# Quantised cross product with residual, then a masked codebook feed-forward layer

A Trainium2 kernel in raw Bass, and a series of changes to it. Each change is traced through the code, then its result is given.

The kernel walks sixteen tiles of 128 rows. Each tile is normalised, quantised and transposed, multiplied by a quantised context held in `r_big`, added to its input as `x1`, then normalised again and transposed into a high and a low F16 part in `r_xT`. The sync queue streams inputs and context in, and spills `x1` and `r_xT` to DRAM; a score matmul against centroid columns gives token and column masks through a normalised softmax. A second phase reloads the spills, multiplies the transposed one by weights that the tensor engine builds from codebooks and one-hot codes, and adds the masked result to `x1`. Several buffers are reused under new names in that phase, and every order between engines and copies comes from counted semaphores.

## The inputs

The reference program's inputs, by name, type and shape:

~~~text
x: float32 [2, 1024, 2048]
ctx_4096: float32 [2, 2048, 2048]
L0_xattn_x1_scale: float32 [1]
L0_xattn_x1_zp: float32 [1]
L0_xattn_x2_scale: float32 [1]
L0_xattn_x2_zp: float32 [1]
L0_ffn_codebooks: float32 [32, 128, 64]
L0_ffn_bias: float32 [2048]
L0_ffn_ln_weight: float32 [32]
L0_ffn_codes: int32 [32, 2048]
L0_ffn_centroids: int32 [32, 32]
~~~

## The kernel

This version passes the check below.

~~~python
from contextlib import ExitStack
import numpy as np
import concourse.bass as bass
from concourse import mybir
ALU = mybir.AluOpType
ACT = mybir.ActivationFunctionType
AX = mybir.AxisListType
F32 = mybir.dt.float32
F16 = mybir.dt.float16
U8 = mybir.dt.uint8
I32 = mybir.dt.int32
P = 128
NB = 512
EPS = 1e-5
X_SCALE = 256.0
W_TOP = 2.0 ** 14
TINY = 2.0 ** -100
def wait(engine, semaphore, value):
    if not (isinstance(value, int) and value <= 0):
        engine.wait_ge(semaphore, value)
class Tile:
    def __init__(self, t, half=None, odd=None):
        self.t = t
        self.half = t // 2 if half is None else half
        self.odd = t % 2 if odd is None else odd
def xattn_ffn(nc, x, ctx, s1, z1, s2, z2, codebooks, bias, lnw, codes, centroids, out):
    B, S, D = x.shape
    K, N = ctx.shape[1], ctx.shape[2]
    C, J, SUB = codebooks.shape
    O = codes.shape[1]
    NCL = centroids.shape[1]
    T = B * S // P
    TB = T // B
    KP = K // (2 * P)
    KT = D // P
    OB = O // NB
    G = KT // 4
    assert (T, TB, KP, KT, OB, N, D, K, J, SUB, C) == (16, 8, 8, 16, 4, 2048, 2048, 2048, P, 64, 32)
    x_v = x.rearrange("b s d -> (b s) d").rearrange("(t p) d -> t p d", p=P)
    out_v = out.rearrange("b s d -> (b s) d").rearrange("(t p) d -> t p d", p=P)
    ctx_v = [ctx[b].rearrange("(k p e) (h n) -> k h p e n", p=P, e=2, h=2) for b in range(B)]
    x1_dram = nc.dram_tensor("x1_spill", [T, P, D], F32).ap()
    xT_dram = nc.dram_tensor("x2T_spill", [T + 1, P, D], F32).ap()
    codes_dram = nc.dram_tensor("codes_u8", [OB, C, NB], U8).ap()
    cent_dram = nc.dram_tensor("centroids_u8", [C, NCL], U8).ap()
    with ExitStack() as es:
        def sb(name, shape, dt):
            return es.enter_context(nc.sbuf_tensor(name, shape, dt))
        def sem(name):
            return es.enter_context(nc.semaphore(name))
        r_big = sb("r_big", [P, 3 * KT * 2 * NB], F16)
        r_x = sb("r_x", [P, 2 * D], F32)
        r_x1 = sb("r_x1", [P, D], F32)
        r_x2 = sb("r_x2", [P, D], F32)
        r_xT = sb("r_xT", [P, 2 * D], F16)
        r_ctx = sb("r_ctx", [P, 2 * 2 * N // 2], F32)
        r_q1T = sb("r_q1T", [P, 2 * K], F16)
        w0 = sb("w0", [P, KT, 2, NB], F16)
        q1 = sb("q1", [P, K], U8)
        cbh = sb("cbh", [P, C, SUB], F16)
        cbl = sb("cbl", [P, C, SUB], F16)
        id16 = sb("id16", [P, P], F16)
        id32 = sb("id32", [P, P], F32)
        cw = sb("cw", [P, KT, 2 * NCL], F16)
        scores = sb("scores", [P, T, NCL], F32)
        score_lo = sb("score_lo", [P, NCL], F32)
        tmask = sb("tmask", [P, T], F32)
        cmask = sb("cmask", [P, NCL], F32)
        lnw_b = sb("lnw_b", [P, NCL], F32)
        stats1 = sb("stats1", [P, 4, 6], F32)
        stats2 = sb("stats2", [P, 4, 6], F32)
        sv = sb("sv", [P, 32], F32)
        q2 = r_big[:, 0:KP * 2 * N].rearrange("p (k e n) -> p k e n", k=KP, e=2)
        c8 = r_big[:, KP * 2 * N:].bitcast(U8).rearrange("p (k e n) -> p k e n", k=KP, e=2)
        codes0 = r_big[:, 6 * 2 * N:8 * 2 * N].bitcast(U8)[:, 0:C * NB]
        xt = [r_x[:, 0:D], r_x[:, D:2 * D]]
        x1 = r_x1[:, :]
        x2 = r_x2[:, :]
        xT = r_xT[:, :].rearrange("p (v k t) -> p v k t", v=2, k=KT)
        stage = [r_ctx[:, h * N:(h + 1) * N].rearrange("p (e n) -> p e n", e=2) for h in range(2)]
        q1T = [r_q1T[:, h * K:(h + 1) * K] for h in range(2)]
        cb32 = r_x1[:, :].rearrange("p (c s) -> p c s", c=C)
        codes32 = r_xT[0:C, :].bitcast(I32)
        cent32 = r_ctx[0:C, 0:NCL].bitcast(I32)
        codes8 = r_q1T[0:C, K:K + O // 2].bitcast(U8)
        cent8 = stats2[0:C, :, :].rearrange("p a b -> p (a b)").bitcast(U8)[:, 0:NCL]
        cent8_b = scores[:, :, :].rearrange("p a b -> p (a b)").bitcast(U8)[:, 0:C * NCL]
        cent_hot = r_q1T[:, K + O // 2:K + O // 2 + C * NCL]
        hot0 = [r_x2[:, h * NB:(h + 1) * NB].bitcast(F16) for h in range(2)]
        w123 = r_big[:, :].rearrange("p (w n) -> p w n", n=2 * NB)
        xo = [r_x[:, h * 3 * NB:(h + 1) * 3 * NB] for h in range(2)]
        y_u = r_x[:, 6 * NB:7 * NB]
        y_v = r_x[:, 7 * NB:8 * NB]
        bias_b = r_x1[:, :]
        xTin = [r_ctx[:, h * D:(h + 1) * D].bitcast(F16).rearrange("p (v k t) -> p v k t", v=2, k=KT)
                for h in range(2)]
        hot = [r_q1T[:, h * 2 * NB:(h + 1) * 2 * NB] for h in range(2)]
        code_g = [r_xT[:, h * D:(h + 1) * D].bitcast(U8) for h in range(2)]
        sm = [r_x2[:, h * T * NCL:(h + 1) * T * NCL].rearrange("p (t k) -> p t k", t=T) for h in range(3)]
        sm_col = [r_x2[:, 3 * T * NCL + h * T:3 * T * NCL + (h + 1) * T] for h in range(4)]
        def col(i, n=1):
            return sv[:, i:i + n]
        s1_c, s2_c, z1_c, z2_c = col(0), col(1), col(2), col(3)
        rs, ss, nz1, nz2 = col(4, 2), col(6), col(7), col(8)
        rs_pm, xs_pm = col(9, 2), col(11, 2)
        eps_c, mhalf, lane = col(13), col(14), col(15)
        wmax, wscale, winv = col(16), col(17), col(18)
        mv1, mv2 = col(19, 2), col(21, 2)
        v1, r1, ab1 = col(23), col(24), col(25, 3)
        v2, r2, ab2 = col(28), col(29), sb("ab2", [P, 3], F32)[:, :]
        t1, fence = col(30), col(31)
        wpow = sb("wpow", [P, 2], F32)
        half_c = sb("half_c", [P, T], F32)
        ps = es.enter_context(nc.psum_tensor("ps", [P, 8, NB], F32))
        q_ps = ps[:, 4, :].bitcast(F16).rearrange("p (k t) -> p k t", k=KP)
        x_ps = [ps[:, 5, :], ps[:, 6, :]]
        s_ps = ps[:, 7, :]
        cw_ps = ps[:, 0:2, :].rearrange("p a b -> p (a b)").rearrange("p (k n) -> p k n", k=KT)
        w_ps = [ps[:, 4:6, :], ps[:, 6:8, :]]
        consts_loaded = sem("consts_loaded")
        cb_loaded = sem("cb_loaded")
        codes_loaded = sem("codes_loaded")
        cent_loaded = sem("cent_loaded")
        codes8_ready = sem("codes8_ready")
        cent8_ready = sem("cent8_ready")
        codes_stored = sem("codes_stored")
        cent_stored = sem("cent_stored")
        codes0_loaded = sem("codes0_loaded")
        cent_b_loaded = sem("cent_b_loaded")
        pool_consts = sem("pool_consts")
        ids_cleared = sem("ids_cleared")
        id32_ready = sem("id32_ready")
        id16_ready = sem("id16_ready")
        scalars = sem("scalars_ready")
        w_abs = sem("w_absmax")
        w_all = sem("w_absmax_all")
        w_scaled = sem("w_scale_steps")
        cbh_ready = sem("cbh_ready")
        cbl_ready = sem("cbl_ready")
        cent_hot_ready = sem("cent_hot_ready")
        cw_done = sem("cw_done")
        cw_ready = sem("cw_ready")
        hot0_ready = sem("hot0_ready")
        w0_built = sem("w0_built")
        w0_dve = sem("w0_drained_dve")
        w0_act = sem("w0_drained_act")
        x_loaded = [sem("x_loaded_even"), sem("x_loaded_odd")]
        ctx_loaded = [sem("ctx_loaded_left"), sem("ctx_loaded_right")]
        c8_ready = sem("c8_ready")
        q2_act = sem("q2_by_act")
        q2_dve = sem("q2_by_dve")
        q2_used = sem("q2_used")
        st1_done = sem("stats1_done")
        mv1_ready = sem("mv1_ready")
        ln1_var, ln1_rstd, ln1_scale, ln1_prod, ln1_ready = [
            sem(f"ln1_{n}") for n in ("var", "rstd", "scale", "prod", "ready")]
        st2_done = sem("stats2_done")
        mv2_ready = sem("mv2_ready")
        ln2_var, ln2_rstd, ln2_scale, ln2_ready = [sem(f"ln2_{n}") for n in ("var", "rstd", "scale", "ready")]
        q1_ready = sem("q1_ready")
        q1_turned = sem("q1_turned")
        q1T_ready = sem("q1T_ready")
        main_done = sem("main_done")
        x1_written = sem("x1_written")
        x1_stored = sem("x1_stored")
        x2_ready = sem("x2_ready")
        x2_turned = sem("x2_turned")
        hi_ready = sem("hi_ready")
        lo_ready = sem("lo_ready")
        xT_stored = sem("xT_stored")
        score_done = sem("score_done")
        score_lo_out = sem("score_lo_out")
        score_kept = sem("score_kept")
        soft = sem("softmax_steps")
        soft_var = sem("softmax_var")
        soft_rstd = sem("softmax_rstd")
        soft_shifted = sem("softmax_shifted")
        soft_exp = sem("softmax_exp")
        masks_part = sem("masks_part")
        masks_ready = sem("masks_ready")
        bias_loaded = sem("bias_loaded")
        group_loaded = [sem("code_group_even"), sem("code_group_odd")]
        hot_ready = sem("hot_ready")
        w_built = sem("w_built")
        w_drained = sem("w_drained")
        xT_loaded = [sem("xT_loaded_even"), sem("xT_loaded_odd")]
        xo_loaded = [sem("xo_loaded_even"), sem("xo_loaded_odd")]
        y_done = sem("y_done")
        y_biased = sem("y_biased")
        y_masked = sem("y_masked")
        out_ready = sem("out_ready")
        out_stored = [sem("out_stored_even"), sem("out_stored_odd")]
        block = es.enter_context(nc.Block())
        CHUNKS = [[0, 1, 2], [3, 4, 5], [6, 7, 8], [9, 10, 11], [12, 13], [14, 15], [], []]
        def q2_by_dve(k, h):
            return h == 0 or k >= 6
        def walk(engine, tile, first, last):
            pairs = (last - first + 1) // 2
            with engine.Fori(0, pairs) as i:
                tile(Tile(i * 2 + first, i + first // 2, first % 2))
                tile(Tile(i * 2 + (first + 1), i + (first + 1) // 2, (first + 1) % 2))
        @block.sync
        def _(sp):
            def load_x(t, n):
                return sp.dma_start(xt[t.odd], x_v[t.t]).then_inc(x_loaded[t.odd], 16)
            def load_ctx(b, k, h):
                wait(sp, c8_ready, (b * KP + k - 1) * 2 + h + 1)
                sp.dma_start(stage[h], ctx_v[b][k, h]).then_inc(ctx_loaded[h], 16)
            load_x(Tile(0), 0)
            for c, src in ((s1_c, s1), (s2_c, s2), (z1_c, z1), (z2_c, z2), (lnw_b[:, :], lnw)):
                sp.dma_start(c, src.partition_broadcast(P)).then_inc(consts_loaded, 16)
            sp.dma_start(codes32, codes).then_inc(codes_loaded, 16)
            sp.dma_start(cent32, centroids).then_inc(cent_loaded, 16)
            sp.dma_start(cb32, codebooks.rearrange("c j s -> j c s")).then_inc(cb_loaded, 16)
            sp.wait_ge(codes8_ready, 1)
            sp.dma_start(codes_dram.rearrange("b c n -> c b n"),
                         codes8.rearrange("c (b n) -> c b n", b=OB)).then_inc(codes_stored, 16)
            sp.wait_ge(cent8_ready, 1)
            sp.dma_start(cent_dram, cent8).then_inc(cent_stored, 16)
            load_ctx(0, 0, 0)
            load_ctx(0, 0, 1)
            sp.wait_ge(cent_stored, 16)
            sp.dma_start(cent8_b, cent_dram.rearrange("c k -> (c k)").partition_broadcast(P)).then_inc(cent_b_loaded, 16)
            sp.wait_ge(codes_stored, 16)
            sp.dma_start(codes0, codes_dram[0].rearrange("c n -> (c n)").partition_broadcast(P)).then_inc(codes0_loaded, 16)
            for k in range(1, KP):
                load_ctx(0, k, 0)
                load_ctx(0, k, 1)
                if k == 3:
                    load_x(Tile(1), 0)
            def tile(t, more_ctx=False, more_x=True):
                if more_ctx:
                    load_ctx(1, t.t, 0)
                    load_ctx(1, t.t, 1)
                if not (isinstance(t.t, int) and t.t == 0):
                    store_xT(t, -1)
                sp.wait_ge(x1_written, t.t * 4 + 4)
                sp.dma_start(x1_dram[t.t], x1).then_inc(x1_stored, 16)
                if more_x:
                    load_x(Tile(t.t + 2, t.half + 1, t.odd), 0)
            def store_xT(t, d):
                sp.wait_ge(lo_ready, (t.t + d) * 4 + 4)
                sp.dma_start(xT_dram[t.t + (d + 1)], r_xT[:, :].bitcast(F32)).then_inc(xT_stored, 16)
            tile(Tile(0), more_ctx=True)
            walk(sp, lambda t: tile(t, more_ctx=True), 1, 6)
            tile(Tile(7), more_ctx=True)
            tile(Tile(8))
            walk(sp, lambda t: tile(t), 9, 12)
            tile(Tile(13))
            tile(Tile(14), more_x=False)
            tile(Tile(15), more_x=False)
            sp.wait_ge(xT_stored, 16 * 15)
            sp.dma_start(r_ctx[:, 0:D], xT_dram[1]).then_inc(xT_loaded[0], 16)
            store_xT(Tile(15), 0)
            sp.wait_ge(x1_stored, 16 * T)
            sp.wait_ge(x2_ready, T)
            sp.dma_start(bias_b, bias.partition_broadcast(P)).then_inc(bias_loaded, 16)
            sp.wait_ge(xT_stored, 16 * T)
            sp.wait_ge(score_done, T)
            def step2(t, n_use, blocks, group=None, first=False, prev=True):
                w = len(blocks) * NB
                if group is not None:
                    wait(sp, hot_ready, (group - 1) * 4)
                    sp.dma_start(code_g[t.odd], codes_dram.rearrange("b (g c) n -> (b g) (c n)", c=8)[group + 4]
                                 .partition_broadcast(P)).then_inc(group_loaded[t.odd], 16)
                if not first:
                    wait(sp, y_done, n_use[0])
                    sp.dma_start(r_ctx[:, t.odd * D:(t.odd + 1) * D], xT_dram[t.t + 1]).then_inc(xT_loaded[t.odd], 16)
                wait(sp, out_stored[t.odd], n_use[1])
                sp.dma_start(xo[t.odd][:, 0:w], x1_dram[t.t][:, blocks[0] * NB:(blocks[-1] + 1) * NB]).then_inc(xo_loaded[t.odd], 16)
            def store(t, n_out, blocks):
                for n, ob in enumerate(blocks):
                    sp.wait_ge(out_ready, n_out + n + 1)
                    sp.dma_start(out_v[t.t][:, ob * NB:(ob + 1) * NB], xo[t.odd][:, n * NB:(n + 1) * NB]).then_inc(out_stored[t.odd], 16)
            step2(Tile(0), (0, 0), [0], group=0, first=True)
            step2(Tile(1), (0, 0), [0], group=1)
            store(Tile(0), 0, [0])
            for t in (2, 3):
                step2(Tile(t), (t - 1, 16 * (t // 2)), [0], group=t)
                store(Tile(t - 1), t - 1, [0])
            with sp.Fori(0, 2) as i:
                for j in range(4):
                    t = Tile(i * 4 + (4 + j), i * 2 + (4 + j) // 2, j % 2)
                    step2(t, (t.t - 1, t.half * 16), [0], group=t.t)
                    store(Tile(t.t - 1, 0, 1 - t.odd), t.t - 1, [0])
            with sp.Fori(0, 2) as i:
                for j in range(2):
                    t = Tile(i * 2 + (12 + j), i + (12 + j) // 2, j % 2)
                    step2(t, (t.t - 1, t.half * 16), [0])
                    store(Tile(t.t - 1, 0, 1 - t.odd), t.t - 1, [0])
            blocks = [1, 2, 3]
            step2(Tile(0), (T - 1, 16 * 8), blocks)
            store(Tile(15), 15, [0])
            step2(Tile(1), (T, 16 * 8), blocks)
            store(Tile(0), T, blocks)
            with sp.Fori(0, 7) as i:
                for j in range(2):
                    t = Tile(i * 2 + (2 + j), i + 1, j)
                    step2(t, (t.t * 3 + (T - 3), t.half * 48 + 128), blocks)
                    store(Tile(t.t - 1, 0, 1 - t.odd), t.t * 3 + (T - 3), blocks)
            store(Tile(15), T + 45, blocks)
            for s in out_stored:
                sp.wait_ge(s, 16 * 8 * 4)
        @block.gpsimd
        def _(pool):
            nc.gpsimd.memset(id32[:, :], 0.0).then_inc(ids_cleared, 1)
            nc.gpsimd.memset(eps_c, EPS)
            nc.gpsimd.memset(mhalf, -0.5)
            nc.gpsimd.memset(half_c[:, :], -0.5)
            nc.gpsimd.memset(xs_pm[:, 0:1], X_SCALE)
            nc.gpsimd.memset(xs_pm[:, 1:2], -X_SCALE)
            nc.gpsimd.iota(lane, [[0, 1]], base=0, channel_multiplier=1,
                           allow_small_or_imprecise_dtypes=True).then_inc(pool_consts, 1)
            pool.wait_ge(ids_cleared, 1)
            nc.gpsimd.affine_select(out=id32[:, :], in_=id32[:, :], compare_op=ALU.not_equal, fill=1.0, base=0,
                                    pattern=[[-1, P]], channel_multiplier=1).then_inc(id32_ready, 1)
            pool.wait_ge(pool_consts, 1)
            def ln1(t):
                pool.wait_ge(mv1_ready, t.t + 1)
                nc.gpsimd.tensor_tensor(v1, mv1[:, 1:2], eps_c, ALU.add).then_inc(ln1_var, 1)
                pool.wait_ge(ln1_var, t.t + 1)
                nc.gpsimd.tensor_tensor(r1, v1, mhalf, ALU.pow).then_inc(ln1_rstd, 1)
                pool.wait_ge(ln1_rstd, t.t + 1)
                wait(pool, q1_ready, t.t)
                nc.gpsimd.tensor_tensor(ab1[:, 0:2], r1.to_broadcast([P, 2]), rs_pm, ALU.mult).then_inc(ln1_scale, 1)
                pool.wait_ge(ln1_scale, t.t + 1)
                nc.gpsimd.tensor_tensor(t1, mv1[:, 0:1], ab1[:, 1:2], ALU.mult).then_inc(ln1_prod, 1)
                pool.wait_ge(ln1_prod, t.t + 1)
                nc.gpsimd.tensor_tensor(ab1[:, 2:3], t1, z1_c, ALU.add).then_inc(ln1_ready, 1)
            def ln2(t):
                pool.wait_ge(mv2_ready, t.t + 1)
                nc.gpsimd.tensor_tensor(v2, mv2[:, 1:2], eps_c, ALU.add).then_inc(ln2_var, 1)
                pool.wait_ge(ln2_var, t.t + 1)
                nc.gpsimd.tensor_tensor(r2, v2, mhalf, ALU.pow).then_inc(ln2_rstd, 1)
                pool.wait_ge(ln2_rstd, t.t + 1)
                wait(pool, x2_ready, t.t)
                nc.gpsimd.tensor_tensor(ab2[:, 0:2], r2.to_broadcast([P, 2]), xs_pm, ALU.mult).then_inc(ln2_scale, 1)
                pool.wait_ge(ln2_scale, t.t + 1)
                nc.gpsimd.tensor_tensor(ab2[:, 2:3], mv2[:, 0:1], ab2[:, 1:2], ALU.mult).then_inc(ln2_ready, 1)
            pool.wait_ge(scalars, 4)
            ln1(Tile(0))
            pool.wait_ge(w_abs, 1)
            nc.gpsimd.partition_all_reduce(wmax, wpow[:, 0:1], P, bass.bass_isa.ReduceOp.max).then_inc(w_all, 1)
            def tile(t):
                ln1(Tile(t.t + 1))
                ln2(t)
            ln1(Tile(1))
            ln2(Tile(0))
            walk(pool, tile, 1, 6)
            tile(Tile(7))
            tile(Tile(8))
            walk(pool, tile, 9, 14)
            ln2(Tile(15))
            pool.wait_ge(soft_var, 1)
            nc.gpsimd.tensor_tensor(sm_col[2], sm_col[1], half_c[:, :], ALU.pow).then_inc(soft_rstd, 1)
            pool.wait_ge(masks_part, 1)
            nc.gpsimd.partition_all_reduce(cmask[:, :], lnw_b[:, :], P, bass.bass_isa.ReduceOp.max).then_inc(masks_ready, 1)
        @block.scalar
        def _(act):
            def quantise(t):
                act.wait_ge(x_loaded[t.odd], t.half * 16 + 16)
                act.wait_ge(ln1_ready, t.t + 1)
                wait(act, q1_turned, t.t)
                nc.scalar.activation(q1[:, :], xt[t.odd], ACT.Identity, bias=ab1[:, 2:3],
                                     scale=ab1[:, 0:1]).then_inc(q1_ready, 1)
            def drain_q1T(t):
                act.wait_ge(q1_turned, t.t + 1)
                wait(act, main_done, t.t * 4 - 4)
                nc.scalar.activation(q1T[t.odd], ps[:, 4, :].bitcast(U8), ACT.Identity, bias=nz1).then_inc(q1T_ready, 1)
            def normalise(t):
                act.wait_ge(ln2_ready, t.t + 1)
                wait(act, x2_turned, t.t * 4)
                nc.scalar.activation(x2, x1, ACT.Identity, bias=ab2[:, 2:3], scale=ab2[:, 0:1]).then_inc(x2_ready, 1)
            def drain_hi(t, g):
                act.wait_ge(x2_turned, t.t * 4 + (g + 1))
                if g == 0:
                    wait(act, score_done, t.t)
                    wait(act, xT_stored, t.t * 16)
                nc.scalar.activation(xT[:, 0, 4 * g:4 * g + 4, :], x_ps[g % 2].rearrange("p (k t) -> p k t", k=4),
                                     ACT.Copy).then_inc(hi_ready, 1)
            def widen(b, k, h):
                act.wait_ge(c8_ready, (b * KP + k) * 2 + h + 1)
                if b == 0 and k == 6 and h == 0:
                    act.wait_ge(hot0_ready, KT)
                if b == 1:
                    act.wait_ge(main_done, 4 * TB) if k == KP - 1 else act.wait_ge(q2_used, k + 1)
                cols = slice(h * N // 2, (h + 1) * N // 2)
                nc.scalar.activation(q2[:, k, :, cols], c8[:, k, :, cols], ACT.Identity, bias=nz2).then_inc(q2_act, 1)
            act.wait_ge(id32_ready, 1)
            nc.scalar.activation(id16[:, :], id32[:, :], ACT.Copy).then_inc(id16_ready, 1)
            act.wait_ge(scalars, 4)
            quantise(Tile(0))
            act.wait_ge(cbl_ready, 1)
            drain_q1T(Tile(0))
            act.wait_ge(cw_done, 1)
            nc.scalar.activation(cw[:, :, :], cw_ps, ACT.Copy).then_inc(cw_ready, 1)
            for k in range(KP):
                widen(0, k, 0)
                widen(0, k, 1)
                for w in CHUNKS[k]:
                    if w % 2:
                        act.wait_ge(w0_built, w + 1)
                        nc.scalar.activation(w0[:, w, :, :], w_ps[1], ACT.Copy).then_inc(w0_act, 1)
                if k == 5:
                    quantise(Tile(1))
                if k == 6:
                    act.wait_ge(codes_stored, 16)
                    act.wait_ge(cw_done, 1)
                    drain_q1T(Tile(1))
            def tile(t, last=False):
                before = Tile(t.t - 1, None if isinstance(t.t, int) else 0, 1 - t.odd)
                normalise(before)
                drain_hi(before, 0)
                drain_hi(before, 1)
                if not last:
                    quantise(Tile(t.t + 1, t.half + t.odd, 1 - t.odd))
                drain_hi(before, 2)
                drain_hi(before, 3)
                if not last:
                    drain_q1T(Tile(t.t + 1, t.half + t.odd, 1 - t.odd))
            walk(act, tile, 1, 6)
            mine = [(k, h) for k in range(KP) for h in range(2) if not q2_by_dve(k, h)]
            normalise(Tile(6))
            widen(1, *mine[0])
            drain_hi(Tile(6), 0)
            drain_hi(Tile(6), 1)
            widen(1, *mine[1])
            quantise(Tile(8))
            widen(1, *mine[2])
            drain_hi(Tile(6), 2)
            drain_hi(Tile(6), 3)
            widen(1, *mine[3])
            drain_q1T(Tile(8))
            widen(1, *mine[4])
            widen(1, *mine[5])
            tile(Tile(8))
            walk(act, tile, 9, 14)
            tile(Tile(15), last=True)
            normalise(Tile(15))
            for g in range(G):
                drain_hi(Tile(15), g)
            act.wait_ge(soft_shifted, 1)
            nc.scalar.activation(sm[0], sm[1], ACT.Exp).then_inc(soft_exp, 1)
        @block.tensor
        def _(pe):
            def turn_q1(t):
                pe.wait_ge(q1_ready, t.t + 1)
                wait(pe, q1T_ready, t.t)
                pairs = q1[:, :].bitcast(F16)
                for k in range(KP):
                    mm = pe.transpose(q_ps[:, k, :], pairs[:, k * P:(k + 1) * P], id16[:, :])
                mm.then_inc(q1_turned, 1)
            def turn_x2(t, g):
                if g == 0:
                    pe.wait_ge(x2_ready, t.t + 1)
                if g >= 2:
                    pe.wait_ge(lo_ready, t.t * 4 + (g - 1))
                for k in range(4):
                    mm = pe.transpose(x_ps[g % 2][:, k * P:(k + 1) * P],
                                      x2[:, (4 * g + k) * P:(4 * g + k + 1) * P], id32[:, :])
                mm.then_inc(x2_turned, 1)
            def score(t):
                pe.wait_ge(lo_ready, t.t * 4 + 4)
                wait(pe, score_kept, t.t)
                for k in range(KT):
                    pe.matmul(s_ps[:, 0:2 * NCL], xT[:, 0, k, :], cw[:, k, :], start=(k == 0), stop=False)
                for k in range(KT):
                    mm = pe.matmul(s_ps[:, 0:NCL], xT[:, 1, k, :], cw[:, k, 0:NCL], start=False, stop=(k == KT - 1))
                mm.then_inc(score_done, 1)
            def product(t, k, e, n):
                lhs = q1T[t.odd].rearrange("p (k t e) -> p k t e", k=KP, e=2)
                return pe.matmul(ps[:, n, :], lhs[:, k, :, e], q2[:, k, e, n * NB:(n + 1) * NB],
                                 start=(k == 0 and e == 0), stop=(k == KP - 1 and e == 1))
            def tile(t, last=False):
                before = Tile(t.t - 1, 0, 1 - t.odd)
                pe.wait_ge(q1T_ready, t.t + 1)
                for n in range(4):
                    wait(pe, x1_written, t.t * 4 + (n - 3))
                    for k in range(KP):
                        if n == 3 and k == KP // 2 and not last:
                            turn_q1(Tile(t.t + 1, 0, 1 - t.odd))
                        for e in range(2):
                            mm = product(t, k, e, n)
                    mm.then_inc(main_done, 1)
                    if n == 1:
                        turn_x2(before, 0)
                        turn_x2(before, 1)
                    if n == 2:
                        turn_x2(before, 2)
                        turn_x2(before, 3)
                score(before)
            def tile_by_pairs(t, between, ready):
                pe.wait_ge(q1T_ready, t.t + 1)
                for k in range(KP):
                    between(k)
                    for h in range(2):
                        ready(k, h)
                        for e in range(2):
                            for n in (2 * h, 2 * h + 1):
                                if k == 0 and e == 0:
                                    wait(pe, x1_written, t.t * 4 + (n - 3))
                                mm = product(t, k, e, n)
                                if k == KP - 1 and e == 1:
                                    mm.then_inc(main_done, 1)
                    if t.t == TB - 1 and k < KP - 1:
                        mm.then_inc(q2_used, 1)
            def build(w, c, banks, one_hot, signal):
                for v, cb in ((0, cbh), (1, cbl)):
                    for e in range(2):
                        mm = pe.matmul(banks[e * SUB:(e + 1) * SUB, v, :], cb[:, 2 * c + e, :],
                                       one_hot[:, e * NB:(e + 1) * NB], start=True, stop=True)
                mm.then_inc(signal, 1)
            pe.wait_ge(id16_ready, 1)
            turn_q1(Tile(0))
            pe.wait_ge(cbh_ready, 1)
            pe.wait_ge(cbl_ready, 1)
            pe.wait_ge(cent_hot_ready, 1)
            for k in range(KT):
                for v, cb in ((0, cbh), (1, cbl)):
                    for e in range(2):
                        mm = pe.matmul(cw_ps[e * SUB:(e + 1) * SUB, k, v * NCL:(v + 1) * NCL], cb[:, 2 * k + e, :],
                                       cent_hot[:, (2 * k + e) * NCL:(2 * k + e + 1) * NCL], start=True, stop=True,
                                       skip_group_check=True)
            mm.then_inc(cw_done, 1)
            def between_0(k):
                for w in CHUNKS[k]:
                    pe.wait_ge(hot0_ready, w + 1)
                    if w == 0:
                        pe.wait_ge(q1T_ready, 1)
                    if w >= 2:
                        pe.wait_ge(w0_act if w % 2 else w0_dve, w // 2)
                    build(w, w, w_ps[w % 2], hot0[w % 2], w0_built)
                if k == 0:
                    pe.wait_ge(cw_ready, 1)
                if k == KP - 1:
                    pe.wait_ge(w0_dve, KT // 2)
                    pe.wait_ge(w0_act, KT // 2)
                    turn_q1(Tile(1))
            tile_by_pairs(Tile(0), between_0, lambda k, h: pe.wait_ge(q2_act, 2 * k + h + 1))
            walk(pe, tile, 1, 6)
            def between_7(k):
                if k == 4:
                    turn_x2(Tile(6), 0)
                    turn_x2(Tile(6), 1)
                if k == 6:
                    turn_x2(Tile(6), 2)
                    turn_x2(Tile(6), 3)
                if k == 7:
                    turn_q1(Tile(8))
            tile_by_pairs(Tile(7), between_7, lambda k, h: None)
            score(Tile(6))
            def between_8(k):
                if k == 4:
                    turn_x2(Tile(7), 0)
                    turn_x2(Tile(7), 1)
                if k == 6:
                    turn_x2(Tile(7), 2)
                    turn_x2(Tile(7), 3)
                if k == 7:
                    turn_q1(Tile(9))
            def ready_8(k, h):
                all_ = [(a, b) for a in range(k + 1) for b in range(2) if (a, b) <= (k, h)]
                if q2_by_dve(k, h):
                    pe.wait_ge(q2_dve, sum(q2_by_dve(*a) for a in all_))
                else:
                    pe.wait_ge(q2_act, 2 * KP + sum(not q2_by_dve(*a) for a in all_))
            tile_by_pairs(Tile(8), between_8, ready_8)
            score(Tile(7))
            walk(pe, tile, 9, 14)
            tile(Tile(15), last=True)
            for g in range(G):
                turn_x2(Tile(15), g)
            score(Tile(15))
            def y_block(xin, w, bank, before_k=None):
                for k in range(KT):
                    if before_k is not None:
                        before_k(k)
                    pe.matmul(ps[:, bank, :], xin[:, 0, k, :], w(k, 0), start=(k == 0), stop=False)
                    pe.matmul(ps[:, bank, :], xin[:, 0, k, :], w(k, 1), start=False, stop=False)
                    mm = pe.matmul(ps[:, bank, :], xin[:, 1, k, :], w(k, 0), start=False, stop=(k == KT - 1))
                mm.then_inc(y_done, 1)
            pe.wait_ge(x1_written, 4 * T)
            pe.wait_ge(score_kept, T)
            with pe.Fori(0, 3) as i:
                for j in range(4):
                    t = Tile(i * 4 + j, i * 2 + j // 2, j % 2)
                    pe.wait_ge(xT_loaded[t.odd], t.half * 16 + 16)
                    pe.wait_ge(y_biased, t.t)
                    def between(k, i=i, j=j):
                        if k < 6 or k % 3:
                            return
                        c = k // 3 - 2
                        pe.wait_ge(hot_ready, i * 16 + (4 * j + c + 1))
                        pe.wait_ge(w_drained, i * 16 + (4 * j + c + 1))
                        build(None, 4 * j + c, w_ps[c % 2], hot[c % 2], w_built)
                    y_block(xTin[t.odd], lambda k, v: w0[:, k, v, :], t.odd, between)
            with pe.Fori(0, 2) as i:
                for j in range(2):
                    pe.wait_ge(xT_loaded[j], i * 16 + 16 * 7)
                    pe.wait_ge(y_biased, i * 2 + (12 + j))
                    y_block(xTin[j], lambda k, v: w0[:, k, v, :], j)
            pe.wait_ge(w_drained, 2 + 3 * KT)
            with pe.Fori(0, T // 2) as i:
                for j in range(2):
                    pe.wait_ge(xT_loaded[j], i * 16 + 16 * 9)
                    for n in range(3):
                        m = 3 * j + n
                        pe.wait_ge(y_biased, i * 6 + (T + m))
                        y_block(xTin[j], lambda k, v, n=n: w123[:, n * KT + k, v * NB:(v + 1) * NB], m % 2)
        @block.vector
        def _(dve):
            def bn1(t):
                dve.wait_ge(x_loaded[t.odd], t.half * 16 + 16)
                for n in range(4):
                    bn = nc.vector.bn_stats(stats1[:, n, :], xt[t.odd][:, n * NB:(n + 1) * NB])
                bn.then_inc(st1_done, 1)
                dve.wait_ge(st1_done, t.t + 1)
                nc.vector.memset(fence, 0.0)
                nc.vector.bn_aggr(mv1, stats1[:, :, :]).then_inc(mv1_ready, 1)
            def quantise_ctx(b, k, h):
                dve.wait_ge(ctx_loaded[h], (b * KP + k) * 16 + 16)
                if b == 1:
                    dve.wait_ge(q2_act, k * 2 + (h + 1))
                slot = c8[:, k, :, :] if isinstance(k, int) else c8[:, bass.ds(k, 1), :, :].rearrange("p a e n -> p (a e) n")
                nc.vector.tensor_scalar(slot[:, :, h * N // 2:(h + 1) * N // 2], stage[h], rs[:, 1:2], z2_c,
                                        ALU.mult, ALU.add).then_inc(c8_ready, 1)
            def residual(t, n):
                cols = slice(n * NB, (n + 1) * NB)
                dve.wait_ge(main_done, t.t * 4 + (n + 1))
                if n == 0:
                    wait(dve, x1_stored, t.t * 16)
                    wait(dve, x2_ready, t.t)
                nc.vector.scalar_tensor_tensor(x1[:, cols], ps[:, n, :], ss, xt[t.odd][:, cols],
                                               ALU.mult, ALU.add).then_inc(x1_written, 1)
                dve.wait_ge(x1_written, t.t * 4 + (n + 1))
                bn = nc.vector.bn_stats(stats2[:, n, :], x1[:, cols])
                if n == 3:
                    bn.then_inc(st2_done, 1)
                    dve.wait_ge(st2_done, t.t + 1)
                    nc.vector.memset(fence, 0.0)
                    nc.vector.bn_aggr(mv2, stats2[:, :, :]).then_inc(mv2_ready, 1)
            def drain_lo(t, g):
                dve.wait_ge(hi_ready, t.t * 4 + (g + 1))
                nc.vector.tensor_tensor(xT[:, 1, 4 * g:4 * g + 4, :], x_ps[g % 2].rearrange("p (k t) -> p k t", k=4),
                                        xT[:, 0, 4 * g:4 * g + 4, :], ALU.subtract).then_inc(lo_ready, 1)
            def keep_score(t):
                dve.wait_ge(score_done, t.t + 1)
                nc.vector.tensor_copy(score_lo[:, :], s_ps[:, NCL:2 * NCL]).then_inc(score_lo_out, 1)
                dve.wait_ge(score_lo_out, t.t + 1)
                where = scores[:, t.t, :] if isinstance(t.t, int) else scores[:, bass.ds(t.t, 1), :].rearrange("p a k -> p (a k)")
                nc.vector.tensor_tensor(where, s_ps[:, 0:NCL], score_lo[:, :], ALU.add).then_inc(score_kept, 1)
            dve.wait_ge(consts_loaded, 16 * 5)
            nc.vector.reciprocal(rs, sv[:, 0:2]).then_inc(scalars, 1)
            nc.vector.tensor_tensor(ss, s1_c, s2_c, ALU.mult)
            nc.vector.tensor_scalar(sv[:, 7:9], sv[:, 2:4], -1.0, None, ALU.mult).then_inc(scalars, 1)
            dve.wait_ge(scalars, 2)
            nc.vector.tensor_copy(rs_pm[:, 0:1], rs[:, 0:1]).then_inc(scalars, 1)
            nc.vector.tensor_scalar(rs_pm[:, 1:2], rs[:, 0:1], -1.0, None, ALU.mult).then_inc(scalars, 1)
            dve.wait_ge(codes_loaded, 16)
            nc.vector.tensor_copy(codes8, codes32).then_inc(codes8_ready, 1)
            dve.wait_ge(cent_loaded, 16)
            nc.vector.tensor_copy(cent8, cent32).then_inc(cent8_ready, 1)
            bn1(Tile(0))
            dve.wait_ge(cb_loaded, 16)
            nc.vector.tensor_reduce(wpow[:, 0:1], cb32, AX.XY, ALU.max, apply_absolute_value=True).then_inc(w_abs, 1)
            dve.wait_ge(w_all, 1)
            nc.vector.tensor_scalar(wpow[:, 1:2], wmax, TINY, None, ALU.max).then_inc(w_scaled, 1)
            dve.wait_ge(w_scaled, 1)
            nc.vector.tensor_scalar(wpow[:, 0:1].bitcast(I32), wpow[:, 1:2].bitcast(I32), 0x7F800000, None,
                                    ALU.bitwise_and).then_inc(w_scaled, 1)
            dve.wait_ge(w_scaled, 2)
            nc.vector.tensor_scalar(winv, wpow[:, 0:1], 1.0 / (W_TOP * X_SCALE), None, ALU.mult)
            nc.vector.reciprocal(wpow[:, 1:2], wpow[:, 0:1]).then_inc(w_scaled, 1)
            dve.wait_ge(w_scaled, 3)
            nc.vector.tensor_scalar(wscale, wpow[:, 1:2], W_TOP, None, ALU.mult).then_inc(w_scaled, 1)
            dve.wait_ge(w_scaled, 4)
            nc.vector.tensor_scalar(cbh[:, :, :], cb32, wscale, None, ALU.mult).then_inc(cbh_ready, 1)
            dve.wait_ge(cbh_ready, 1)
            nc.vector.scalar_tensor_tensor(cbl[:, :, :].rearrange("p c s -> p (c s)"), r_x1[:, :], wscale,
                                           cbh[:, :, :].rearrange("p c s -> p (c s)"),
                                           ALU.mult, ALU.subtract).then_inc(cbl_ready, 1)
            dve.wait_ge(cent_b_loaded, 16)
            dve.wait_ge(pool_consts, 1)
            nc.vector.tensor_scalar(cent_hot, cent8_b, lane, None, ALU.is_equal).then_inc(cent_hot_ready, 1)
            for k in range(KP):
                quantise_ctx(0, k, 0)
                quantise_ctx(0, k, 1)
                for w in CHUNKS[k]:
                    dve.wait_ge(codes0_loaded, 16)
                    wait(dve, w0_built, w - 1)
                    nc.vector.tensor_scalar(hot0[w % 2], codes0[:, 2 * w * NB:(2 * w + 2) * NB], lane, None,
                                            ALU.is_equal).then_inc(hot0_ready, 1)
                    if w >= 1 and w % 2:
                        drain_w0 = w - 1
                        dve.wait_ge(w0_built, drain_w0 + 1)
                        nc.vector.tensor_copy(w0[:, drain_w0, :, :], w_ps[0]).then_inc(w0_dve, 1)
                if k == 5:
                    bn1(Tile(1))
            for n in range(4):
                residual(Tile(0), n)
            quantise_ctx(1, 0, 0)
            quantise_ctx(1, 0, 1)
            def tile(t, more_ctx=False, last=False):
                before = Tile(t.t - 1, 0, 1 - t.odd)
                residual(t, 0)
                if not last:
                    bn1(Tile(t.t + 1, t.half + t.odd, 1 - t.odd))
                residual(t, 1)
                drain_lo(before, 0)
                drain_lo(before, 1)
                if more_ctx:
                    quantise_ctx(1, t.t, 0)
                residual(t, 2)
                drain_lo(before, 2)
                drain_lo(before, 3)
                if more_ctx:
                    quantise_ctx(1, t.t, 1)
                residual(t, 3)
                keep_score(before)
            def widen(k, h):
                dve.wait_ge(c8_ready, (KP + k) * 2 + h + 1)
                dve.wait_ge(main_done, 4 * TB) if k == KP - 1 else dve.wait_ge(q2_used, k + 1)
                cols = slice(h * N // 2, (h + 1) * N // 2)
                nc.vector.tensor_scalar(q2[:, k, :, cols], c8[:, k, :, cols], nz2, None, ALU.add).then_inc(q2_dve, 1)
            walk(dve, lambda t: tile(t, more_ctx=True), 1, 6)
            bn1(Tile(8))
            widen(0, 0)
            widen(1, 0)
            quantise_ctx(1, 7, 0)
            widen(2, 0)
            drain_lo(Tile(6), 0)
            drain_lo(Tile(6), 1)
            quantise_ctx(1, 7, 1)
            widen(3, 0)
            widen(4, 0)
            drain_lo(Tile(6), 2)
            drain_lo(Tile(6), 3)
            widen(5, 0)
            for n in range(4):
                residual(Tile(7), n)
            for k in (6, 7):
                widen(k, 0)
                widen(k, 1)
            keep_score(Tile(6))
            bn1(Tile(9))
            for g in range(G):
                drain_lo(Tile(7), g)
            for n in range(4):
                residual(Tile(8), n)
            keep_score(Tile(7))
            walk(dve, lambda t: tile(t), 9, 14)
            tile(Tile(15), last=True)
            for g in range(G):
                drain_lo(Tile(15), g)
            keep_score(Tile(15))
            step = [0]
            def link(ins):
                step[0] += 1
                ins.then_inc(soft, 1)
                dve.wait_ge(soft, step[0])
            def over(c):
                return c.unsqueeze(2).to_broadcast([P, T, NCL])
            dve.wait_ge(score_kept, T)
            link(nc.vector.tensor_scalar(sm[0], scores[:, :, :], winv, None, ALU.mult))
            link(nc.vector.tensor_reduce(sm_col[0], sm[0], AX.X, ALU.add))
            link(nc.vector.tensor_scalar(sm_col[0], sm_col[0], 1.0 / NCL, None, ALU.mult))
            link(nc.vector.tensor_tensor(sm[1], sm[0], over(sm_col[0]), ALU.subtract))
            link(nc.vector.tensor_tensor(sm[2], sm[1], sm[1], ALU.mult))
            link(nc.vector.tensor_reduce(sm_col[0], sm[2], AX.X, ALU.add))
            nc.vector.tensor_scalar(sm_col[1], sm_col[0], 1.0 / NCL, EPS, ALU.mult, ALU.add).then_inc(soft_var, 1)
            dve.wait_ge(soft_rstd, 1)
            link(nc.vector.tensor_tensor(sm[2], sm[1], over(sm_col[2]), ALU.mult))
            link(nc.vector.tensor_tensor(sm[0], sm[2], lnw_b[:, :].unsqueeze(1).to_broadcast([P, T, NCL]), ALU.mult))
            link(nc.vector.tensor_reduce(sm_col[0], sm[0], AX.X, ALU.max))
            nc.vector.tensor_tensor(sm[1], sm[0], over(sm_col[0]), ALU.subtract).then_inc(soft_shifted, 1)
            dve.wait_ge(soft_exp, 1)
            link(nc.vector.tensor_reduce(sm_col[0], sm[0], AX.X, ALU.add))
            link(nc.vector.tensor_scalar(sm_col[0], sm_col[0], 0.5, None, ALU.mult))
            link(nc.vector.tensor_tensor(sm[1], sm[0], over(sm_col[0]), ALU.is_gt))
            nc.vector.tensor_reduce(tmask[:, :], sm[1], AX.X, ALU.max)
            nc.vector.tensor_reduce(lnw_b[:, :], sm[1].rearrange("p t k -> p k t"), AX.X, ALU.max).then_inc(masks_part, 1)
            dve.wait_ge(bias_loaded, 16)
            dve.wait_ge(masks_ready, 1)
            nc.vector.memset(fence, 0.0).then_inc(w_drained, 2)
            dve.wait_ge(w_drained, 2)
            nc.vector.memset(fence, 0.0).then_inc(y_biased, 1)
            def finish(t, n_done, ob, n, bank, first=False):
                cols = slice(n * NB, (n + 1) * NB)
                token = tmask[:, t.t:t.t + 1] if isinstance(t.t, int) else tmask[:, bass.ds(t.t, 1)]
                kc = NCL // OB
                dve.wait_ge(y_done, n_done + 1)
                nc.vector.scalar_tensor_tensor(y_u, ps[:, bank, :], winv, bias_b[:, ob * NB:(ob + 1) * NB],
                                               ALU.mult, ALU.add).then_inc(y_biased, 1)
                dve.wait_ge(y_biased, n_done + 2)
                nc.vector.scalar_tensor_tensor(
                    y_v.rearrange("p (k o) -> p k o", k=kc), y_u.rearrange("p (k o) -> p k o", k=kc), token,
                    cmask[:, ob * kc:(ob + 1) * kc].unsqueeze(2).to_broadcast([P, kc, NB // kc]),
                    ALU.mult, ALU.mult).then_inc(y_masked, 1)
                dve.wait_ge(y_masked, n_done + 1)
                return xo[t.odd][:, cols]
            def write(t, n_done, loaded, where):
                dve.wait_ge(xo_loaded[t.odd], loaded)
                nc.vector.tensor_tensor(where, y_v, where, ALU.add).then_inc(out_ready, 1)
            with dve.Fori(0, 3) as i:
                for j in range(4):
                    odd = j % 2
                    dve.wait_ge(group_loaded[odd], i * 32 + (j // 2 * 16 + 16))
                    for c in range(6):
                        if c < 4:
                            if not c < 2:
                                dve.wait_ge(w_built, i * 16 + (4 * j + c - 1))
                            nc.vector.tensor_scalar(hot[c % 2], code_g[odd][:, 2 * c * NB:(2 * c + 2) * NB], lane,
                                                    None, ALU.is_equal).then_inc(hot_ready, 1)
                        if c >= 2:
                            w = 4 * j + c - 2
                            dve.wait_ge(w_built, i * 16 + (w + 1))
                            nc.vector.tensor_scalar(
                                w123[:, bass.ds(i * 16 + w, 1), :].rearrange("p a n -> p (a n)"),
                                w_ps[(c - 2) % 2].rearrange("p a n -> p (a n)"), 1.0, None,
                                ALU.mult).then_inc(w_drained, 1)
                    t = Tile(i * 4 + j, i * 2 + j // 2, odd)
                    where = finish(t, t.t, 0, 0, odd)
                    write(t, t.t, t.half * 16 + 16, where)
            with dve.Fori(0, 2) as i:
                for j in range(2):
                    t = Tile(i * 2 + (12 + j), i + 6, j)
                    where = finish(t, t.t, 0, 0, j)
                    write(t, t.t, t.half * 16 + 16, where)
            with dve.Fori(0, T // 2) as i:
                for j in range(2):
                    t = Tile(i * 2 + j, i, j)
                    for n in range(3):
                        m = 3 * j + n
                        where = finish(t, i * 6 + (T + m), n + 1, n, m % 2)
                        write(t, i * 6 + (T + m), i * 16 + 16 * 9, where)
_INS = ["x", "ctx_4096", "L0_xattn_x1_scale", "L0_xattn_x1_zp", "L0_xattn_x2_scale", "L0_xattn_x2_zp",
        "L0_ffn_codebooks", "L0_ffn_bias", "L0_ffn_ln_weight", "L0_ffn_codes", "L0_ffn_centroids"]
def kernel(**inputs):
    import concourse.bacc as _bacc
    from concourse.bass_utils import run_bass_kernel_spmd as _run
    nc = _bacc.Bacc("TRN2", target_bir_lowering=False, num_devices=1)
    arrays, args = {}, []
    for name in _INS:
        a = np.ascontiguousarray(inputs[name])
        arrays[f"in_{name}"] = a
        args.append(nc.dram_tensor(f"in_{name}", a.shape, mybir.dt.from_np(a.dtype), kind="ExternalInput").ap())
    shape = np.shape(inputs["x"])
    args.append(nc.dram_tensor("out_0", shape, F32, kind="ExternalOutput").ap())
    xattn_ffn(nc, *args)
    r = _run(nc, [arrays], core_ids=[0])
    return r.results[0]["out_0"]
~~~

## The check

Each version is built for the chip and then run in the instruction-level simulator with its race detector on. The run must end, and the outputs must be finite and agree with the reference within bounds. A version can fail by a data race (a PSUM bank conflict among them), a semaphore race, a deadlock, NaN or inf, wrong values, a read of memory that it has not written, or a refusal by the build. The simulator fills memory that was never written with NaN and refuses most reads of bytes that still belong to an earlier tile.

## Change 1, to the kernel above

~~~diff
--- before.py
+++ after.py
@@ -207,6 +207,7 @@
                 wait(sp, c8_ready, (b * KP + k - 1) * 2 + h + 1)
                 sp.dma_start(stage[h], ctx_v[b][k, h]).then_inc(ctx_loaded[h], 16)
             load_x(Tile(0), 0)
+            load_x(Tile(0), 1)
             for c, src in ((s1_c, s1), (s2_c, s2), (z1_c, z1), (z2_c, z2), (lnw_b[:, :], lnw)):
                 sp.dma_start(c, src.partition_broadcast(P)).then_inc(consts_loaded, 16)
             sp.dma_start(codes32, codes).then_inc(codes_loaded, 16)
@@ -228,16 +229,21 @@
                 load_ctx(0, k, 1)
                 if k == 3:
                     load_x(Tile(1), 0)
+                    load_x(Tile(1), 1)
             def tile(t, more_ctx=False, more_x=True):
                 if more_ctx:
                     load_ctx(1, t.t, 0)
                     load_ctx(1, t.t, 1)
-                if not (isinstance(t.t, int) and t.t == 0):
-                    store_xT(t, -1)
-                sp.wait_ge(x1_written, t.t * 4 + 4)
-                sp.dma_start(x1_dram[t.t], x1).then_inc(x1_stored, 16)
-                if more_x:
-                    load_x(Tile(t.t + 2, t.half + 1, t.odd), 0)
+                for h in range(2):
+                    sp.wait_ge(x1_written, t.t * 4 + (2 * h + 2))
+                    if more_x:
+                        load_x(Tile(t.t + 2, t.half + 1, t.odd), h)
+                    cols = slice(h * D // 2, (h + 1) * D // 2)
+                    sp.dma_start(x1_dram[t.t][:, cols], x1[:, cols]).then_inc(x1_stored, 16)
+                    if h == 0 and not (isinstance(t.t, int) and t.t == 0):
+                        store_xT(t, -1)
+            def load_xT(t):
+                sp.dma_start(r_ctx[:, t.odd * D:(t.odd + 1) * D], xT_dram[t.t + 1]).then_inc(xT_loaded[t.odd], 16)
             def store_xT(t, d):
                 sp.wait_ge(lo_ready, (t.t + d) * 4 + 4)
                 sp.dma_start(xT_dram[t.t + (d + 1)], r_xT[:, :].bitcast(F32)).then_inc(xT_stored, 16)
@@ -247,12 +253,14 @@
             tile(Tile(8))
             walk(sp, lambda t: tile(t), 9, 12)
             tile(Tile(13))
+            sp.wait_ge(c8_ready, 2 * KP * B)
+            sp.wait_ge(xT_stored, 16 * 13)
+            load_xT(Tile(0))
+            load_xT(Tile(1))
             tile(Tile(14), more_x=False)
             tile(Tile(15), more_x=False)
-            sp.wait_ge(xT_stored, 16 * 15)
-            sp.dma_start(r_ctx[:, 0:D], xT_dram[1]).then_inc(xT_loaded[0], 16)
             store_xT(Tile(15), 0)
-            sp.wait_ge(x1_stored, 16 * T)
+            sp.wait_ge(x1_stored, 32 * T)
             sp.wait_ge(x2_ready, T)
             sp.dma_start(bias_b, bias.partition_broadcast(P)).then_inc(bias_loaded, 16)
             sp.wait_ge(xT_stored, 16 * T)
~~~

The change calls `load_x` twice per tile with a half index, splits the store of `x1` into two column halves, moves `store_xT` between them, and loads two `xT_dram` tiles into `r_ctx` early. Two things are to be checked: whether every write of `xt[t.odd]` by `load_x` follows `residual`'s last read of those columns, and whether `residual`'s wait on `x1_stored` covers both halves of the previous tile.

`load_x` never uses its argument `n`: each call issues `sp.dma_start(xt[t.odd], x_v[t.t])`, a full [128, 2048] write, and adds 16 to `x_loaded[t.odd]`. At the head of the sync queue `load_x(Tile(0), 0)` and `load_x(Tile(0), 1)` stand back to back with no wait between them. The Trainium skill's page "DMA: Bandwidth & Descriptors" states that two copies on one queue are not ordered in their writes; only an awaited completion count orders them. The two writes of `xt[0]` therefore race before `residual` has read anything. Inside `tile`, the `h = 0` call also rewrites all of `xt[t.odd]` at `x1_written` 4t + 2, which does not cover the reads by `residual(t, 2)` and `residual(t, 3)`.

`x1_stored` now gains 32 per tile, while `residual` waits for `t.t * 16`, so half the increments satisfy it. Both later faults are real, but the opening pair waits on nothing and is met first. A chip is harmed too: tile 2's `bn1` waits for 32, which tile 0's two loads already supply.

Verdict: it fails with a data race.

Result: the version failed with a data race.

~~~text
RaceCondition: Single-core race (core 0)
WRITE(r_x) without proper synchronization with prior op WRITE(r_x) that updates x_loaded_even to 16, but this WRITE only waited on x_loaded_even >= 0. Both are SDMA packets (numbered per (queue, engine) ring, over the whole run, in the order their producers registered them): prior is packets on HWDGE queue of SP (qSPDynamicHW) engines 0,1,2,3,4,5,6,7,8,9,10,11,12,13,14,15 (#0 on engine 0); current is packets on HWDGE queue of SP (qSPDynamicHW) engines 0,1,2,3,4,5,6,7,8,9,10,11,12,13,14,15 (#1 on engine 0): same ring (engine 0), but no packet from #0 up to (not including) #1 carries DMB or WB,  [cut]
[cut]
~~~

## Change 2, to the kernel above

~~~diff
--- before.py
+++ after.py
@@ -40,7 +40,7 @@
     out_v = out.rearrange("b s d -> (b s) d").rearrange("(t p) d -> t p d", p=P)
     ctx_v = [ctx[b].rearrange("(k p e) (h n) -> k h p e n", p=P, e=2, h=2) for b in range(B)]
     x1_dram = nc.dram_tensor("x1_spill", [T, P, D], F32).ap()
-    xT_dram = nc.dram_tensor("x2T_spill", [T + 1, P, D], F32).ap()
+    xT_dram = nc.dram_tensor("x2T_spill", [T, P, 2 * D], F16).ap()
     codes_dram = nc.dram_tensor("codes_u8", [OB, C, NB], U8).ap()
     cent_dram = nc.dram_tensor("centroids_u8", [C, NCL], U8).ap()
     with ExitStack() as es:
@@ -231,16 +231,19 @@
             def tile(t, more_ctx=False, more_x=True):
                 if more_ctx:
                     load_ctx(1, t.t, 0)
+                if isinstance(t.t, int) and t.t == TB - 1:
                     load_ctx(1, t.t, 1)
                 if not (isinstance(t.t, int) and t.t == 0):
                     store_xT(t, -1)
+                if more_ctx and not (isinstance(t.t, int) and t.t == TB - 1):
+                    load_ctx(1, t.t, 1)
                 sp.wait_ge(x1_written, t.t * 4 + 4)
                 sp.dma_start(x1_dram[t.t], x1).then_inc(x1_stored, 16)
                 if more_x:
                     load_x(Tile(t.t + 2, t.half + 1, t.odd), 0)
             def store_xT(t, d):
                 sp.wait_ge(lo_ready, (t.t + d) * 4 + 4)
-                sp.dma_start(xT_dram[t.t + (d + 1)], r_xT[:, :].bitcast(F32)).then_inc(xT_stored, 16)
+                sp.dma_start(xT_dram[t.t + d], r_xT[:, :]).then_inc(xT_stored, 16)
             tile(Tile(0), more_ctx=True)
             walk(sp, lambda t: tile(t, more_ctx=True), 1, 6)
             tile(Tile(7), more_ctx=True)
@@ -250,7 +253,7 @@
             tile(Tile(14), more_x=False)
             tile(Tile(15), more_x=False)
             sp.wait_ge(xT_stored, 16 * 15)
-            sp.dma_start(r_ctx[:, 0:D], xT_dram[1]).then_inc(xT_loaded[0], 16)
+            sp.dma_start(xTin[0].rearrange("p v k t -> p (v k t)"), xT_dram[0]).then_inc(xT_loaded[0], 16)
             store_xT(Tile(15), 0)
             sp.wait_ge(x1_stored, 16 * T)
             sp.wait_ge(x2_ready, T)
@@ -265,7 +268,7 @@
                                  .partition_broadcast(P)).then_inc(group_loaded[t.odd], 16)
                 if not first:
                     wait(sp, y_done, n_use[0])
-                    sp.dma_start(r_ctx[:, t.odd * D:(t.odd + 1) * D], xT_dram[t.t + 1]).then_inc(xT_loaded[t.odd], 16)
+                    sp.dma_start(xTin[t.odd].rearrange("p v k t -> p (v k t)"), xT_dram[t.t]).then_inc(xT_loaded[t.odd], 16)
                 wait(sp, out_stored[t.odd], n_use[1])
                 sp.dma_start(xo[t.odd][:, 0:w], x1_dram[t.t][:, blocks[0] * NB:(blocks[-1] + 1) * NB]).then_inc(xo_loaded[t.odd], 16)
             def store(t, n_out, blocks):
~~~

The change gives `xT_dram` T slots of F16, drops the one-slot offset from its indices, and issues most `load_ctx(1, t.t, 1)` calls after `store_xT`. Two things are to be checked: whether `xT_dram[t.t + d]` names the intended slot in every loop turn, and whether the vector engine can reach the `lo_ready` count that `store_xT` awaits without the `stage[1]` load now queued behind it.

`store_xT(t, -1)` writes slot `t.t + d`. The sync loop from 1 to 6 makes three turns with `i * 2 + 1` and `i * 2 + 2`, giving slots 0 to 5; tiles 7 and 8 give 6 and 7, the loop from 9 to 12 gives 8 to 11, tiles 13 to 15 give 12 to 14, and `store_xT(Tile(15), 0)` gives 15. The wait `(t.t + d) * 4 + 4` names the same tile, and the loads read `xT_dram[0]` and `xT_dram[t.t]`. Sixteen slots of 4096 F16 values per partition fit both sides without a cast.

For tiles 1 to 6 the vector queue runs `drain_lo(before, 3)` ahead of `quantise_ctx(1, t.t, 1)`. That drain brings `lo_ready` to 4t, the count `store_xT` awaits, and of this tile's two context loads it needs only the `stage[0]` one, still issued first. The `stage[1]` load then follows, its `c8_ready` count of 16 + 2t supplied by the preceding context row. At tile 7 `quantise_ctx(1, 7, 1)` precedes `drain_lo(Tile(6), 2)`, and there `t.t == TB - 1` puts the load before the store.

Verdict: it passes the check.

Result: the version passed the check.

## Change 3, on top of change 2

~~~diff
--- before.py
+++ after.py
@@ -206,6 +206,8 @@
             def load_ctx(b, k, h):
                 wait(sp, c8_ready, (b * KP + k - 1) * 2 + h + 1)
                 sp.dma_start(stage[h], ctx_v[b][k, h]).then_inc(ctx_loaded[h], 16)
+            def at(t):
+                return t if isinstance(t, int) else sp.snap(t)
             load_x(Tile(0), 0)
             for c, src in ((s1_c, s1), (s2_c, s2), (z1_c, z1), (z2_c, z2), (lnw_b[:, :], lnw)):
                 sp.dma_start(c, src.partition_broadcast(P)).then_inc(consts_loaded, 16)
@@ -231,7 +233,6 @@
             def tile(t, more_ctx=False, more_x=True):
                 if more_ctx:
                     load_ctx(1, t.t, 0)
-                if isinstance(t.t, int) and t.t == TB - 1:
                     load_ctx(1, t.t, 1)
                 if not (isinstance(t.t, int) and t.t == 0):
                     store_xT(t, -1)
@@ -242,8 +243,9 @@
                 if more_x:
                     load_x(Tile(t.t + 2, t.half + 1, t.odd), 0)
             def store_xT(t, d):
-                sp.wait_ge(lo_ready, (t.t + d) * 4 + 4)
-                sp.dma_start(xT_dram[t.t + d], r_xT[:, :]).then_inc(xT_stored, 16)
+                m = at(t.t + d)
+                sp.wait_ge(lo_ready, m * 4 + 4)
+                sp.dma_start(xT_dram[m], r_xT[:, :]).then_inc(xT_stored, 16)
             tile(Tile(0), more_ctx=True)
             walk(sp, lambda t: tile(t, more_ctx=True), 1, 6)
             tile(Tile(7), more_ctx=True)
@@ -590,9 +592,9 @@
                     pe.wait_ge(xT_loaded[t.odd], t.half * 16 + 16)
                     pe.wait_ge(y_biased, t.t)
                     def between(k, i=i, j=j):
-                        if k < 6 or k % 3:
+                        if k % 4 != 2:
                             return
-                        c = k // 3 - 2
+                        c = k // 4
                         pe.wait_ge(hot_ready, i * 16 + (4 * j + c + 1))
                         pe.wait_ge(w_drained, i * 16 + (4 * j + c + 1))
                         build(None, 4 * j + c, w_ps[c % 2], hot[c % 2], w_built)
~~~

The change snaps the tile index in `store_xT`, alters the condition on the `load_ctx(1, t.t, 1)` that precedes it, and spaces the builds in `between` at every fourth `k`. Two things are to be checked: whether `m` names the tile held in `r_xT` in every loop turn, and whether `stage[1]` is loaded once per `k`, each load following `quantise_ctx`'s read of the last.

`at` returns an integer unchanged and otherwise `sp.snap(t)`, evaluated in the loop body on each turn. In the loop from 1 to 6, `m` is `i * 2` and then `i * 2 + 1`, and the same `m` sets both the wait `m * 4 + 4` and the slot `xT_dram[m]`. That wait covers all four `drain_lo` calls of tile m, and `drain_hi` for tile m + 1 waits for `xT_stored` 16(m + 1) before overwriting `r_xT`. The index is right on every turn.

`if more_ctx:` now issues `load_ctx(1, t.t, 1)` for tiles 0 to 7, while the line after `store_xT` issues it again for tiles 0 to 6. At tile 0 `store_xT` is skipped, and both loads of `stage[1]` wait for the same `c8_ready` count, (8 + 0 - 1) * 2 + 2 = 16. The second wait is already met, and nothing waits for `quantise_ctx(1, 0, 1)` or for the first load to land. Two writes of the same bytes are unordered, a data race. A chip is harmed as well: the doubled increments bring `ctx_loaded[1]` to 160, the count `quantise_ctx(1, 1, 1)` awaits for its own data.

Verdict: it fails with a data race.

Result: the version failed with a data race.

~~~text
RaceCondition: Single-core race (core 0)
WRITE(r_ctx) without proper synchronization with prior op WRITE(r_ctx) that updates ctx_loaded_right to 144, but this WRITE only waited on ctx_loaded_right >= 128. Both are SDMA packets (numbered per (queue, engine) ring, over the whole run, in the order their producers registered them): prior is packets on HWDGE queue of SP (qSPDynamicHW) engines 0,1,2,3,4,5,6,7,8,9,10,11,12,13,14,15 (#31 on engine 0); current is packets on HWDGE queue of SP (qSPDynamicHW) engines 0,1,2,3,4,5,6,7,8,9,10,11,12,13,14,15 (#32 on engine 0): same ring (engine 0), but no packet from #31 up to (not including) #32 ca [cut]
[cut]
~~~

## Change 4, on top of change 2

~~~diff
--- before.py
+++ after.py
@@ -590,9 +590,9 @@
                     pe.wait_ge(xT_loaded[t.odd], t.half * 16 + 16)
                     pe.wait_ge(y_biased, t.t)
                     def between(k, i=i, j=j):
-                        if k < 6 or k % 3:
+                        if k % 4 != 2:
                             return
-                        c = k // 3 - 2
+                        c = k // 4
                         pe.wait_ge(hot_ready, i * 16 + (4 * j + c + 1))
                         pe.wait_ge(w_drained, i * 16 + (4 * j + c + 1))
                         build(None, 4 * j + c, w_ps[c % 2], hot[c % 2], w_built)
~~~

The change moves the four weight builds that `between` places inside `y_block` from `k` = 6, 9, 12, 15 to `k` = 2, 6, 10, 14. Two things are to be checked: whether the `hot_ready` and `w_drained` counts awaited at each build can be reached before the vector engine waits for that tile's `y_done`, and whether each `w_ps[c % 2]` is drained before `build` rewrites it.

The new test passes `k` = 2, 6, 10, 14, and `c = k // 4` gives 0 to 3, four builds in sixteen steps. Build g = 4t + c waits for `hot_ready` and `w_drained` of g + 1, and `w_drained` starts at 2. For each tile the vector queue writes hot 0, hot 1, hot 2, then drain 0, hot 3, drain 1, drain 2, drain 3, and only then enters `finish`, which waits for `y_done`. Builds 0 and 1 need `w_drained` of at most 4t + 2, which earlier tiles have supplied, and this tile's hot 0 and hot 1, which await none of its builds. Builds 2 and 3 need hot 2, hot 3 and drains 0 and 1, which of this tile's builds await only 0 and 1. The preceding tile's `y_done` was signalled before this tile's `y_block`, so no circle closes.

From g = 2 on, `w_ps[c % 2]` was last written by build g - 2; before that, the tensor queue's wait for `score_kept` T follows the last reads of those banks. A count of g + 1, less the initial 2, is g - 1 drains, covering builds 0 to g - 2. The running sum lies in bank 0 or 1 and the builds in banks 4 to 7; the Trainium skill's page "PSUM — Partial Sum Buffer" limits a group start's clearing to the output's bank.

Verdict: it passes the check.

Result: the version passed the check.

## Change 5, on top of change 4

~~~diff
--- before.py
+++ after.py
@@ -259,7 +259,6 @@
             sp.wait_ge(x2_ready, T)
             sp.dma_start(bias_b, bias.partition_broadcast(P)).then_inc(bias_loaded, 16)
             sp.wait_ge(xT_stored, 16 * T)
-            sp.wait_ge(score_done, T)
             def step2(t, n_use, blocks, group=None, first=False, prev=True):
                 w = len(blocks) * NB
                 if group is not None:
~~~

The change removes the sync queue's wait for `score_done` to reach T before the `step2` loads begin. Two things are to be checked: whether the remaining waits order the first `code_g` loads after `score(Tile(15))` has read `xT`, which shares `r_xT`, and whether they order the first `xo` loads after the last reads of `xt`, which shares `r_x`.

`code_g[0]` is `r_xT[:, 0:D].bitcast(U8)`, the bytes of `xT[:, 0, :, :]`. `score(Tile(15))` waits for `lo_ready` 64 and `score_kept` 15, and its first sixteen matmuls read those bytes. On the sync queue `store_xT(Tile(15), 0)` waits for the same `lo_ready` 64; after it come `x1_stored` 256, `x2_ready` 16 and `xT_stored` 256. The first three counts come from drains, spills of `x1` and normalisation, and the last from a copy that itself only reads `r_xT`. None follows the score matmuls. In the first `step2`, `wait(sp, hot_ready, (group - 1) * 4)` has the value -4, which `wait` skips. The code load may therefore overwrite the high part while the tensor engine is reading it.

The first `xo` loads write columns 0 to 511 and 1536 to 2047 of `r_x`, all inside `xt[0]`, last read by `residual(Tile(14), n)`. `tile(Tile(15), more_x=False)` waited for `x1_written` 64, which includes those reads, so this place holds. The race on `r_xT` is real on a chip too: the last tile's scores could use code bytes.

Verdict: it fails with a data race.

Result: the version failed with a data race.

~~~text
RaceCondition: Single-core race (core 0)
WRITE(r_xT) without proper synchronization with prior op READ(r_xT) which is PE instruction #2017, but this WRITE is only synchronized with PE instructions through #2016. The current op is SDMA packets on HWDGE queue of SP (qSPDynamicHW) engines 0,1,2,3,4,5,6,7,8,9,10,11,12,13,14,15 (#94 on engine 0).
Prior Instruction I-2510 :  PE Matmult wait:S[score_kept]>=15 out=[dt.float32@ps_set+3584:[[4096, 128], [1, 64]]] in=[dt.float16@cw_set:[[1024, 128], [1, 64]], dt.float16@r_xT_set:[[4096, 128], [1, 128]]] start_tensor_calc=True stop_tensor_calc=False tile_size=(128, 128) tile_position=(0, 0) 
[cut]
~~~
